# A change to a kernel

A Trainium2 kernel in raw Bass. Each change is traced through the code before it is run; then its result is given, and at the end why.

## The inputs

From the reference program:

~~~python
kernel_name = 'mk_adj_preln_d1_adj_r2_cb8bfc'
_drawn_inputs = setup_inputs
def setup_inputs(seed: int=0):
    np.random.seed(seed)
    _w = jnp.asarray
    def _rec_inputs():
        import jax
        import jax.numpy as jnp
        _gk = jax.random.key(seed)
        x = -0.0002928 + 1 * jax.random.normal(jax.random.fold_in(_gk, 1), (4096, 256), jnp.float32)
        _a = jax.random.bernoulli(jax.random.fold_in(_gk, 2), 0.000976562, (4096, 4096))
        adj = _a.astype(jnp.int32)
        return (x, adj)
    x, adj = _rec_inputs()
    def _L0_gnn_setup():
        import jax, jax.numpy as jnp
        import numpy as np
        N_X, N_NEIGH, D_IN, D_HID, D_OUT = (4096, 4096, 256, 32, 128)
        NEG_BIG = -9000000000000000.0
        key = jax.random.key(seed)
        ks = jax.random.split(key, 16)
        s_in = 1.0 / np.sqrt(D_IN)
        s_hid = 1.0 / np.sqrt(D_HID)
        return {'x': jax.random.normal(ks[0], (N_X, D_IN), jnp.float32), 'neigh': jax.random.normal(ks[1], (N_NEIGH, D_IN), jnp.float32), 'adj': jax.random.randint(ks[2], (N_X, N_NEIGH), 0, 2, jnp.int32), 'Wx1': jax.random.uniform(ks[3], (D_IN, D_HID), jnp.float32, -s_in, s_in), 'bx1': jnp.zeros((D_HID,), jnp.float32), 'Wx2': jax.random.uniform(ks[4], (D_HID, D_HID), jnp.float32, -s_hid, s_hid), 'bx2': jnp.zeros((D_HID,), jnp.float32), 'Wn1': jax.random.uniform(ks[5], (D_IN, D_HID), jnp.float32, -s_in, s_in), 'bn1': jnp.zeros((D_HID,), jnp.float32), 'Wn2': jax.random.uniform(ks[6], (D_HID, D_HID), jnp.float32, -s_hid, s_hid), 'bn2': jnp.zeros((D_HID,), jnp.float32), 'Wv': jax.random.uniform(ks[7], (D_IN, D_OUT), jnp.float32, -s_in, s_in), 'bv': jnp.zeros((D_OUT,), jnp.float32), 'Wfx': jax.random.uniform(ks[8], (D_IN, D_OUT), jnp.float32, -s_in, s_in), 'bfx': jnp.zeros((D_OUT,), jnp.float32)}
    _L0_gnn_all = _L0_gnn_setup()
    _L0_gnn_in = {k: v for k, v in _L0_gnn_all.items() if k in ('neigh', 'Wx1', 'bx1', 'Wx2', 'bx2', 'Wn1', 'bn1', 'Wn2', 'bn2', 'Wv', 'bv', 'Wfx', 'bfx')}
    del _L0_gnn_all
    return {'x': x, 'adj': adj, 'L0_gnn_neigh': _L0_gnn_in['neigh'], 'L0_gnn_Wx1': _L0_gnn_in['Wx1'], 'L0_gnn_bx1': _L0_gnn_in['bx1'], 'L0_gnn_Wx2': _L0_gnn_in['Wx2'], 'L0_gnn_bx2': _L0_gnn_in['bx2'], 'L0_gnn_Wn1': _L0_gnn_in['Wn1'], 'L0_gnn_bn1': _L0_gnn_in['bn1'], 'L0_gnn_Wn2': _L0_gnn_in['Wn2'], 'L0_gnn_bn2': _L0_gnn_in['bn2'], 'L0_gnn_Wv': _L0_gnn_in['Wv'], 'L0_gnn_bv': _L0_gnn_in['bv'], 'L0_gnn_Wfx': _L0_gnn_in['Wfx'], 'L0_gnn_bfx': _L0_gnn_in['bfx']}
def setup_inputs(seed=0):
    import zlib
    import numpy as np
    out = dict(_drawn_inputs(seed))
    spreads = {'L0_gnn_bx1': (0.0, 2.0),
     'L0_gnn_bx2': (0.0, 0.585),
     'L0_gnn_bn1': (0.0, 2.0),
     'L0_gnn_bn2': (0.0, 2.0),
     'L0_gnn_bv': (0.0, 0.1),
     'L0_gnn_bfx': (0.0, 0.1)}
    factors = {'L0_gnn_Wx1': 8.0, 'L0_gnn_Wx2': 8.0, 'L0_gnn_Wn1': 8.0, 'L0_gnn_Wn2': 8.0}
    for name, (base, spread) in spreads.items():
        noise = np.random.default_rng([zlib.crc32(name.encode()), seed]).standard_normal(out[name].shape)
        drawn = base * np.exp(spread * noise) if base else spread * noise
        out[name] = jnp.asarray(drawn.astype(out[name].dtype))
    for name, factor in factors.items():
        out[name] = (out[name] * factor).astype(out[name].dtype)
    return out
~~~

## The kernel

This version passes the check below. Parts that the changes do not touch are left out, as marked.

~~~python
import concourse.bass as bass
from concourse import mybir
from contextlib import ExitStack
def preln_gnn(nc, x, adj, neighT, wide, hidden, out):
    f32, bf16, f16, i32, u32 = (mybir.dt.float32, mybir.dt.bfloat16, mybir.dt.float16, mybir.dt.int32,
                                mybir.dt.uint32)
    ALU = mybir.AluOpType
    ACT = mybir.ActivationFunctionType
    AX = mybir.AxisListType
    P = 128
    N, D = x.shape
    M = adj.shape[1]
    KD = D // P
    R = 4
    G = N // (P * R)
    NT = N // P
    GW = P * R
    H = hidden.shape[0]
    DO = D // 2
    TW = DO + H
    MC = M // P
    Q = M // 512
    BIG = float(2 ** 100)
    EPS = 1e-5
    CELL = 512
    NK = M // CELL
    SEG = 4
    NC = SEG * 8
    NCAND = 3 * NC
    RANKS = 16
    J = 3
    X = RANKS - J
    CH = 2
    E = R * CH
    EXPBITS = 0x7F800000
    ROWBASE = (127 + 9) * 512
    NONE = 8192
    PKX, PKS, PKR, PKQ = 0, X, X + 1, X + 2
    PKW = X + 2 + H
    assert N == M and KD == 2 and CELL * NK == M and NK == 8
    x_v = x.rearrange("(g p r) d -> g p r d", p=P, r=R)
    adj_v = adj.rearrange("(g p r) m -> g p r m", p=P, r=R)
    out_v = out.rearrange("(g p r) d -> g p r d", p=P, r=R)
    PARTS = [[(0, R // 2), (R // 2, R)]] * G
    ROOTS = [(0, 1), (1, 3), (3, 5), (5, 7), (7, 8)]
    ROOTS_BY = [next(n for n, (g0, g1) in enumerate(ROOTS) if g0 <= g < g1) + 1 for g in range(G)]
    PARTS_BY = [sum(len(PARTS[i]) for i in range(g + 1)) for g in range(G)]
    ctx = ExitStack()
    with ctx:
        def sb(name, shape, dt=f32):
            return ctx.enter_context(nc.sbuf_tensor(name, shape, dt))
        def sem(name):
            return ctx.enter_context(nc.semaphore(name))
        table = nc.dram_tensor("table", (M + 1, TW), f32).ap()
        tab_w = table[0:M].rearrange("(g p r) d -> g p r d", p=P, r=R)
        tab_r = table[0:M].rearrange("(c p) d -> p c d", p=P)
        ident = sb("ident", [P, P])
        identb = sb("identb", [P, P], bf16)
        bitdiag = sb("bitdiag", [P, NK, P], bf16)
        before = sb("before", [P, P], bf16)
        ones16 = sb("ones16", [1, P], f16)
        colcode = sb("colcode", [1, CELL], f16)
        onesf = sb("onesf", [P, P])
        onesrow = onesf[0:1, :]
        meanw = sb("meanw", [P, 1])
        colno = sb("colno", [P, CH * P], f16)
        rowno = sb("rowno", [P, P], f16)
        colid = sb("colid", [P, 1])
        negslot = sb("negslot", [P, CH, X])
        nowhere = sb("nowhere", [P, RANKS])
        unused = sb("unused", [P, RANKS])
        halfneg = sb("halfneg", [P, 2 * R])
        wide_all = sb("wide_all", [P, 2 * KD * TW + TW])
        wide_w = {s: wide_all[:, o:o + KD * TW].rearrange("p (k w) -> p k w", k=KD)
                  for s, o in (("n", 0), ("x", KD * TW + TW))}
        bias_n = wide_all[:, KD * TW:KD * TW + TW]
        bias_x = sb("bias_x", [P, TW])
        bias_rows = sb("bias_rows", [P, 2, TW], bf16)
        onesb = sb("onesb", [P, P], bf16)
        hid_w = sb("hid_w", [H, R * H + H + 2])
        w2xT = hid_w[:, 0:R * H]
# ... lines 82 to 88 left out
        vmean = sb("vmean", [1, TW])
        xall = sb("xall", [P, NT, D])
        stats = sb("stats", [P, R, 6])
        meanvar = sb("meanvar", [P, NT, 2])
        vareps = sb("vareps", [P, NT])
        rstd = sb("rstd", [P, NT])
        shift = sb("shift", [P, NT])
        tx = sb("tx", [P, R * H])
        txT = sb("txT", [R * H, P])
        pk = sb("pk", [P, NT, PKW + 1])
        NA = 3
        NB = 3
        adjt = [sb(f"adjt{b}", [P, M], i32) for b in range(NA)]
        bitsall = sb("bitsall", [P, NB, M], bf16)
        bits = [bitsall[:, b, :] for b in range(NB)]
        tab = [t.rearrange("p (r w) -> p r w", r=R) for t in
# ... lines 105 to 107 left out
               [taball[:, b].rearrange("p r w -> p (r w)") for b in range(2)]]
        adjsum = sb("adjsum", [P, NT])
        cand = sb("cand", [P, R, NCAND])
        cand2 = sb("cand2", [P, R, NCAND])
# ... lines 112 to 120 left out
        unmask = [sb(f"unmask{b}", [P, R, RANKS]) for b in range(2)]
        index = [sb(f"index{b}", [P, R, RANKS], u32) for b in range(2)]
        count = sb("count", [P, NT])
        extra = sb("extra", [P, R], bf16)
        ends = sb("ends", [P, NT])
        passed = sb("passed", [P, R, CH * P], f16)
        pick = [sb(f"pick{b}", [P, R, CH * P]) for b in range(2)]
# ... lines 128 to 137 left out
        NCB = 3
        colsall = sb("colsall", [P, NCB, R, J + CH, TW])
        cols = [colsall[:, b] for b in range(NCB)]
        staged = colsall[:].rearrange("p b r j w -> p (b r j w)")[:, 0:NT * D].rearrange("p (g k w) -> p g k w", g=G, k=KD)
        prod = wide_all[:, 0:R * J * H].rearrange("p (r j h) -> p r j h", r=R, j=J)
        prodx = sb("prodx", [P, E, H])
# ... lines 144 to 155 left out
        xprob = sb("xprob", [P, E])
        bad = sb("bad", [P, 2, NT])
        badsum = sb("badsum", [P, 1])
        flag = sb("flag", [1, 1], i32)
        spare = colsall[:].rearrange("p b r j w -> p (b r j w)")
        d_adjt = [adjt[b][:] for b in range(2)]
        L = adjt[2][:].bitcast(f32)
        naT = bitsall[:, 1:NB, :].rearrange("p b m -> p (b m)").bitcast(f32)[0:H + 1, :]
        masked = bits[0]
        V = spare[:, 0:MC * DO].rearrange("p (c d) -> p c d", d=DO)
        na = spare[:, MC * DO:MC * TW].rearrange("p (c h) -> p c h", h=H)
        negpart = [spare[:, MC * TW + 512 * k:MC * TW + 512 * (k + 1)] for k in range(2)]
        PT = [spare[:, MC * TW + 512 * (2 + k):MC * TW + 512 * (3 + k)] for k in range(2)]
        d_q = hgrp[:].rearrange("p r d -> p (r d)")[:, 0:R * (H + 1)].rearrange("p (r h) -> p r h", r=R)
        xag = rowsT[0][0:H + 1, 0, :]
        TAIL = MC * TW + 512 * 4
# ... lines 172 to 178 left out
        psS = [ctx.enter_context(nc.psum_tensor(f"psS{b}", [P, 512], f32)) for b in range(2)]
        psT2 = ctx.enter_context(nc.psum_tensor("psT2", [P, 1024], f32))
        psT = [psT2[:, 512 * k:512 * (k + 1)] for k in range(KD)]
        psW = ctx.enter_context(nc.psum_tensor("psW", [P, 1024], f32))
        psE = ctx.enter_context(nc.psum_tensor("psE", [P, 512], f32))
        psO = ctx.enter_context(nc.psum_tensor("psO", [P, 512], f32))
# ... lines 185 to 200 left out
        NNW, NXW = 1, 3
# ... lines 202 to 230 left out
        bias_ready = sem("bias_ready")
        adj_loaded = [sem(f"adj_loaded{b}") for b in range(NA)]
        adj_read = sem("adj_read")
        searched = sem("searched")
# ... lines 235 to 305 left out
        d_xpose = sem("d_xpose")
        d_pt = [sem(f"d_pt{k}") for k in range(2)]
        d_agg = sem("d_agg")
        d_rinv = sem("d_rinv")
        d_xres = sem("d_xres")
        d_right = sem("d_right")
        d_stored = sem("d_stored")
        pe_gate, dve_gate = sem("pe_gate"), sem("dve_gate")
        NPC = 11
        def tiles(g):
            return slice(R * g, R * (g + 1))
        def groups(g0, g1):
            return slice(R * g0, R * g1)
        def exists(g):
            return 0 <= g < G
        block = ctx.enter_context(nc.Block())
        @block.sync
        def _(sp):
            def load_adj(t):
                if t >= NA:
                    sp.wait_ge(adj_read, t - NA + 1)
                sp.dma_start(adjt[t % NA][:], adj_v[t // R, :, t % R, :]).then_inc(adj_loaded[t % NA], 16)
            def load_x(g):
                sp.dma_start(xall[:, tiles(g), :], x_v[g]).then_inc(x_loaded[g], 16)
            sp.dma_start(wide_all[:, 0:KD * TW + TW], wide[0:P, 0:KD * TW + TW]).then_inc(n_weights_loaded, 16)
            for j in range(1, G, 2):
                sp.dma_start(staged[:, j], neighT[j]).then_inc(n_loaded[j], 16)
            def store(g):
                sp.wait_ge(result_ready, g + 1)
                sp.dma_start(out_v[g], xall[:, tiles(g), :]).then_inc(out_stored, 16)
            load_x(0)
            load_adj(0)
            load_adj(1)
            sp.wait_ge(table_stored[5], 16)
            load_adj(2)
            load_x(1)
            load_adj(3)
            load_x(2)
            for t in range(NA + 1, NT):
                load_adj(t)
                if t in (R, R + 1):
                    load_x(t - 1)
                if t % R == 1 and t >= 2 * R and t // R + 3 < G:
                    load_x(t // R + 3)
                if t >= 17 and t % R == 1:
                    store((t - 17) // R)
            for g in range(R, G):
                store(g)
            sp.wait_ge(flag_ready, 1)
            incomplete = sp.value_load(flag[0:1, 0:1], min_val=0, max_val=1)
            with sp.If(incomplete != 0):
                sp.dma_start(V, tab_r[:, :, 0:DO]).then_inc(d_table, 16)
                sp.dma_start(na, tab_r[:, :, DO:TW]).then_inc(d_table, 16)
                for r in range(2):
                    sp.dma_start(d_adjt[r], adj_v[0, :, r, :]).then_inc(d_adj[r], 16)
                def dense_loads(g, last):
                    sp.wait_ge(d_right, R * g + 1)
                    sp.dma_start(xres, x_v[g, :, :, DO:D]).then_inc(d_xres, 16)
                    for r in range(2, R):
                        sp.wait_ge(d_mask, R * g + r - 1)
                        sp.dma_start(d_adjt[r % 2], adj_v[g, :, r, :]).then_inc(d_adj[r % 2], 16)
                    for r in range(0 if last else 2):
                        sp.wait_ge(d_mask, R * g + r + 3)
                        sp.dma_start(d_adjt[r], adj_v[g + 1, :, r, :]).then_inc(d_adj[r], 16)
                with sp.Fori(0, G - 1) as g:
                    dense_loads(g, False)
                dense_loads(G - 1, True)
            sp.wait_ge(out_stored, 16 * G)
        @block.gpsimd
        def _(pool):
            nfilled = [0]
            def fill(t, v):
                nc.gpsimd.memset(t, v).then_inc(filled, 1)
                nfilled[0] += 1
            def select(m, op, fill_, base, mult=1, step=-1, n=P):
                pool.wait_ge(filled, nfilled[0])
                nc.gpsimd.affine_select(out=m, in_=m, compare_op=op, fill=fill_, base=base,
                                        pattern=[[step, n]], channel_multiplier=mult).then_inc(filled, 1)
                nfilled[0] += 1
            def count_up(t, n, base, mult=0, step=1):
                nc.gpsimd.iota(t, pattern=[[step, n]], base=base, channel_multiplier=mult,
                               allow_small_or_imprecise_dtypes=True).then_inc(consts_ready, 1)
            def add_values(j):
                pool.wait_ge(tab_ready, j + 1)
                pool.wait_ge(vsum_added, j)
                nc.gpsimd.tensor_tensor(vsum, vsum, tab[j][:, :, 0:DO], ALU.add).then_inc(vsum_added, 1)
            def roots(n):
                g0, g1 = ROOTS[n]
                ts = groups(g0, g1)
                pool.wait_ge(var_ready, R * g1)
                nc.gpsimd.tensor_scalar(vareps[:, ts], meanvar[:, ts, 1], EPS, None, ALU.add).then_inc(vareps_ready, 1)
                pool.wait_ge(vareps_ready, n + 1)
                nc.gpsimd.tensor_tensor(rstd[:, ts], vareps[:, ts], halfneg[:, 0:R * (g1 - g0)], ALU.pow).then_inc(rstd_ready, 1)
            def gather(g):
                b = g % NCB
                def own(r):
                    for j in range(J):
                        nc.gpsimd.indirect_dma_start(cols[b][:, r, j, :], None, table[:, :],
                                                     bass.IndirectOffsetOnAxis(ap=index[g % 2][:, r, j:j + 1], axis=0),
                                                     bounds_check=bound, oob_is_err=False).then_inc(gathered[b], 16)
                def others():
                    pool.wait_ge(xindex_ready, g + 1)
                    for e in range(E):
                        if g == G - 1 and e == E - 2:
                            pool.sem_inc(last_rows, 1)
                        nc.gpsimd.indirect_dma_start(cols[b][:, e // CH, J + e % CH, :], None, table[:, :],
                                                     bass.IndirectOffsetOnAxis(ap=xindex[:, e:e + 1], axis=0),
                                                     bounds_check=bound, oob_is_err=False).then_inc(xgathered[b], 16)
                if g >= NCB:
                    pool.wait_ge(mixed, g - NCB + 1)
                for i, (r0, r1) in enumerate(PARTS[g]):
                    if i == 1 and g in (0, 1, 3, 5):
                        roots((0, 1, 3, 5).index(g) + 1)
                    pool.wait_ge(index_ready, PARTS_BY[g] - len(PARTS[g]) + i + 1)
                    for r in range(r0, r1):
                        own(r)
                others()
            fill(ident[:], 0.0)
            select(ident[:], ALU.not_equal, 1.0, 0)
            fill(vsum, 0.0)
            fill(identb[:], 0.0)
            fill(before[:], 1.0)
            fill(nowhere[:], float(2 ** 20))
            fill(unused[:], -BIG)
            select(identb[:], ALU.not_equal, 1.0, 0)
            select(before[:], ALU.is_ge, 0.0, -1, -1, 1)
            count_up(colcode[:], CELL, 0)
            count_up(colno[:], CH * P, 0)
            count_up(rowno[:], P, 1)
            count_up(colid[:], 1, 0, 1)
            nc.gpsimd.iota(negslot[:], pattern=[[P, CH], [-1, X]], base=0, channel_multiplier=0,
                           allow_small_or_imprecise_dtypes=True).then_inc(consts_ready, 1)
            pool.wait_ge(filled, nfilled[0])
            nc.gpsimd.memset(nowhere[:, 0:1], float(M + 257)).then_inc(consts_ready, 1)
            nc.gpsimd.memset(unused[:, 0:1], 0.0).then_inc(consts_ready, 1)
            nc.gpsimd.memset(halfneg[:], -0.5).then_inc(consts_ready, 1)
            nc.gpsimd.memset(vmean[:], 0.0).then_inc(consts_ready, 1)
            nc.gpsimd.memset(ones16[:], 1.0).then_inc(consts_ready, 1)
            nc.gpsimd.memset(spare[:, NT * D:], 0.0).then_inc(consts_ready, 1)
            nc.gpsimd.iota(pk[:, :, PKR:PKR + 1], pattern=[[0, NT]], base=-1, channel_multiplier=-1,
                           allow_small_or_imprecise_dtypes=True).then_inc(consts_ready, 1)
            for j in range(G):
                add_values(j)
                if j == 5:
                    roots(0)
            pool.wait_ge(vmean_copied, 1)
            nc.gpsimd.dma_start(table[M:M + 1, :], vmean[:]).then_inc(mean_stored, 16)
            for j in range(G):
                pool.wait_ge(table_stored[j], 16)
            pool.wait_ge(mean_stored, 16)
            pool.wait_ge(consts_ready, NPC + 1)
            pool.wait_ge(wide_made, G)
            bound = pool.to_reg(M)
# ... lines 459 to 461 left out
        def _(pe):
# ... lines 463 to 475 left out
            def wide_n(j):
                pe.wait_ge(n_loaded[j], 16)
                if j >= 2:
                    pe.wait_ge(tab_ready, j - 1)
                for r in range(R):
                    for k in range(KD):
                        o = 512 * (r // 2) + TW * (r % 2)
                        last = nc.tensor.matmul(psN[j % 2][:, o:o + TW], staged[:, j, k, r * P:(r + 1) * P],
                                                wide_w["n"][:, k, :], start=k == 0, stop=k == KD - 1)
                last.then_inc(wide_made, 1)
            def wide_x(g):
# ... lines 487 to 492 left out
                for r in range(R):
# ... lines 494 to 497 left out
                    for k in range(KD):
                        last = nc.tensor.matmul(psW[:, o:o + TW], rowsT[g % 2][:, k, r * P:(r + 1) * P],
                                                wide_w["x"][:, k, :], start=False, stop=r % 2 == 1 and k == KD - 1)
                last.then_inc(wide_made, 1)
            def turn_tx(g):
                pe.wait_ge(tanh_x, g + 1)
                nc.tensor.transpose(psTx, tx[:], ident[:]).then_inc(tx_turned, 1)
            def make_q(g):
                pe.wait_ge(txT_copied, g + 1)
                nc.tensor.matmul(psQ, onesrow, qb[:].rearrange("p r h -> p (r h)"), start=True, stop=False)
                nc.tensor.matmul(psQ, txT[:], qw[:].rearrange("p r h -> p (r h)"), start=False,
                                 stop=True).then_inc(q_made, 1)
            def prepare():
                nc.tensor.matmul(psPrep, w2xT, w2nT, start=True, stop=True).then_inc(qw_made, 1)
            def prepare_bias():
                pe.wait_ge(qw_ready, 1 + R)
                nc.tensor.matmul(psPrep[0:1, :], b2x, w2nT, start=True, stop=True).then_inc(qw_made, 1)
            def search(t):
                b, c = t % 2, t % NB
                pe.wait_ge(adj_read, t + 1)
                if t >= 2:
                    pe.wait_ge(cells_kept, SEG * (t - 1))
                nc.tensor.matmul(psS[b][:], ones16[:], colcode[:], start=True, stop=False)
                for k in range(NK):
                    last = nc.tensor.matmul(psS[b][:], bitdiag[:, k, :], bits[c][:, k * CELL:(k + 1) * CELL],
                                            start=False, stop=k == NK - 1)
                last.then_inc(searched, 1)
            def place_extra(g):
                pe.wait_ge(extra_ready, PARTS_BY[g])
                if g > 0:
                    pe.wait_ge(got_ready, g)
                else:
                    pe.wait_ge(vmean_copied, 1)
                    pe.wait_ge(qw_ready, 2 + R)
                nc.tensor.matmul(psStart, before[:], extra[:], start=True, stop=True).then_inc(start_made, 1)
            def pick_extra(g):
                pe.wait_ge(pick_ready, R * (g + 1))
                pe.wait_ge(start_copied, g + 1)
                pe.wait_ge(ends_ready, g + 1)
                pe.wait_ge(pkx_ready, PARTS_BY[g])
                pe.wait_ge(q_ready, g + 1)
                for e in range(E):
                    r, c = e // CH, e % CH
                    last = nc.tensor.matmul(psPick[:, e, :], pick[g % 2][:, r, c * P:(c + 1) * P], pk[:, R * g + r, 0:PKW],
                                            start=True, stop=True)
                last.then_inc(picked, 1)
            def spread_scores(g):
                pe.wait_ge(spread_ready, g + 1)
                pe.wait_ge(pickT_ready, g + 1)
                if g > 0:
                    pe.wait_ge(result_ready, g)
                for e in range(E):
                    last = nc.tensor.matmul(psSpread[:, e // CH, :], pickT[g % 2][:, e, :], spread[:, e, :],
                                            start=e % CH == 0, stop=e % CH == CH - 1)
                last.then_inc(spread_made, 1)
            def give_back(g):
                pe.wait_ge(pnorm_ready, g + 1)
                for e in range(E):
                    r, c = e // CH, e % CH
                    last = nc.tensor.matmul(psBack[:, e, :], pick[g % 2][:, r, c * P:(c + 1) * P], pnorm[:, r, J:RANKS],
                                            start=True, stop=True)
                last.then_inc(back_made, 1)
            def mix(g):
                b = g % NCB
                pe.wait_ge(xweighted, g + 1)
                pe.wait_ge(backx_ready, g + 1)
                for e in range(E):
                    r, c = e // CH, e % CH
                    last = nc.tensor.matmul(psMix[:, r, :], pickT[g % 2][:, e, :], cols[b][:, r, J + c, 0:DO],
                                            start=c == 0, stop=c == CH - 1)
                last.then_inc(mixed, 1)
            def check():
                pe.wait_ge(check_step, 6)
                nc.tensor.matmul(psCheck, onesf[:], badsum[:], start=True, stop=True).then_inc(check_sum, 1)
            def warm_up(n):
                pe.wait_ge(qw_ready, 2 + R)
                for k in range(n):
                    nc.tensor.matmul(psO[:], identb[:], bitdiag[:, 0:4, :].rearrange("p k w -> p (k w)"), start=True, stop=True)
            def keep_warm(n):
                pe.wait_ge(cells_kept, SEG * NT)
                for k in range(n):
                    nc.tensor.matmul(psS[0][:], bitdiag[:, k % NK, :], bits[(NT - 1) % NB][:, 0:CELL], start=True, stop=True)
            pe.wait_ge(n_weights_loaded, 16 * NNW)
            for j in range(G):
# ... lines 582 to 608 left out
            for i in range(-1, G):
                f = i + 2
                if i == G - 2:
                    keep_warm(8)
                if i >= 0 and exists(i + 1):
                    place_extra(i + 1)
                if i == G - 2:
                    keep_warm(7)
                if exists(f):
                    search(R * f + 1)
                if i >= 0 and exists(i + 1):
                    pick_extra(i + 1)
                if i == G - 1:
# ... lines 622 to 648 left out
            with pe.If(incomplete != 0):
# ... lines 650 to 658 left out
                with pe.Fori(0, G) as g:
# ... lines 660 to 665 left out
                    for r in range(R):
# ... lines 667 to 673 left out
                        def weights_T(u):
                            pe.wait_ge(d_pt[u % 2], (Q // 2) * t + u // 2 + 1)
                            for c in range(4):
                                last = nc.tensor.transpose(dbank[2 + u % 2][:, c * P:(c + 1) * P],
                                                           L[:, (4 * u + c) * P:(4 * u + c + 1) * P], ident[:])
                            last.then_inc(d_xpose, 1)
# ... lines 680 to 682 left out
                        for u in range(Q):
# ... lines 684 to 686 left out
                            for c in range(4):
                                last = nc.tensor.matmul(dbank[4][:, 0:DO], PT[u % 2][:, c * P:(c + 1) * P], V[:, 4 * u + c, :],
                                                        start=(u == 0 and c == 0), stop=(u == Q - 1 and c == 3))
                        last.then_inc(d_agg, 1)
        @block.scalar
        def _(act):
# ... lines 693 to 696 left out
            act.dma_start(bias_x[:], wide[P, 0:TW].partition_broadcast(P)).then_inc(x_weights_loaded, 16)
            def read_adj(t):
                act.wait_ge(adj_loaded[t % NA], 16 * (t // NA + 1))
                if t >= NB:
                    act.wait_ge(searched, t - NB + 1)
                if t == NB - 1:
                    act.wait_ge(vsum_added, 6)
                    for j in range(3, 6):
                        act.wait_ge(table_stored[j], 16)
                nc.scalar.activation(bits[t % NB], adjt[t % NA][:], ACT.Relu,
                                     accum_out=adjsum[:, t:t + 1]).then_inc(adj_read, 1)
            def copy_T(g):
                act.wait_ge(turned, g + 1)
                if g >= 2:
                    act.wait_ge(wide_made, G + g - 1)
                else:
                    act.wait_ge(vsum_added, g + 2)
                    act.wait_ge(table_stored[g + 1], 16)
                nc.scalar.activation(rowsT[g % 2][:].rearrange("p k w -> p (k w)"), psT2[:], ACT.Copy).then_inc(T_copied, 1)
            def tanh_rows(j):
                act.wait_ge(tab_ready, j + 1)
                nc.scalar.activation(tab[j][:, :, DO:TW], tab[j][:, :, DO:TW], ACT.Tanh).then_inc(tanh_n, 1)
                act.wait_ge(tanh_n, j + 1)
                act.dma_start(tab_w[j], tab[j]).then_inc(table_stored[j], 16)
            def normalise(g):
                act.wait_ge(shift_ready, g + 1)
                act.wait_ge(x_loaded[g], 16)
                if g > 0:
                    act.wait_ge(turned, g)
                else:
                    act.wait_ge(vsum_added, 1)
                    act.wait_ge(table_stored[0], 16)
                for r in range(R):
                    t = R * g + r
                    nc.scalar.activation(hgrp[:, r, :], xall[:, t, :], ACT.Relu, scale=rstd[:, t:t + 1],
                                         bias=shift[:, t:t + 1]).then_inc(h_ready, 1)
            def tanh_hid(g):
                act.wait_ge(left_ready, g + 1)
                if g > 0:
                    act.wait_ge(tx_turned, g)
                nc.scalar.activation(tx[:].rearrange("p (a c h) -> p a c h", a=2, c=2), psW_v[:, :, :, DO:TW],
                                     ACT.Tanh).then_inc(tanh_x, 1)
            def copy_txT(g):
                act.wait_ge(tx_turned, g + 1)
                if g > 0:
                    act.wait_ge(q_made, g)
                nc.scalar.activation(txT[:], psTx, ACT.Copy).then_inc(txT_copied, 1)
            def keep_picked(g):
                act.wait_ge(picked, g + 1)
                if g >= 2:
                    act.wait_ge(prodx_ready, g - 1)
                nc.scalar.activation(got[g % 2][:], psPick, ACT.Copy).then_inc(got_ready, 1)
            def extra_rows(g):
                b = g % 2
                act.wait_ge(got_ready, g + 1)
                if g >= 2:
                    act.wait_ge(mixed, g - 1)
                if g == 1:
                    for j in (6, 7):
                        act.wait_ge(table_stored[j], 16)
                for e in range(E):
                    nc.scalar.activation(pickT[b][:, e, :], rowno[:], ACT.Square, bias=got[b][:, e, PKR:PKR + 1]).then_inc(away_from, 1)
                act.wait_ge(away_from, E * (g + 1))
                nc.scalar.activation(pickT[b], pickT[b], ACT.Relu, bias=1.0, scale=-1.0).then_inc(pickT_ready, 1)
            def exponentials(g):
                act.wait_ge(shifted, g + 1)
                nc.scalar.activation(prob[:], masked_s[:], ACT.Exp).then_inc(exp_ready, 1)
            for j in range(G):
                tanh_rows(j)
                if j == 4:
                    read_adj(0)
            read_adj(1)
            normalise(0)
            copy_T(0)
            read_adj(2)
            tanh_hid(0)
            copy_txT(0)
            read_adj(3)
            read_adj(R)
            normalise(1)
            keep_picked(0)
            read_adj(R + 1)
            for i in range(-1, G):
                f = i + 2
                if exists(f):
                    copy_T(f)
                    read_adj(R * f + 2)
                if i >= 0 and exists(i + 1):
                    keep_picked(i + 1)
                if exists(i + 1):
                    extra_rows(i + 1)
                if exists(i):
                    exponentials(i)
                if exists(f):
                    read_adj(R * f + 3)
                if exists(f + 1):
                    normalise(f + 1)
                    read_adj(R * (f + 1))
                if exists(f):
                    tanh_hid(f)
                    copy_txT(f)
                if exists(f + 1):
                    read_adj(R * (f + 1) + 1)
            act.wait_ge(flag_ready, 1)
            incomplete = act.value_load(flag[0:1, 0:1], min_val=0, max_val=1)
            with act.If(incomplete != 0):
                act.wait_ge(result_ready, G)
                act.sem_inc(d_pt[0], 1)
                act.sem_inc(d_stored, 16)
                with act.Fori(0, G) as g:
                    act.wait_ge(d_qturned, g)
                    nc.scalar.activation(d_q, pk[:, bass.ds(g * R, R), PKQ:PKW + 1], ACT.Copy).then_inc(d_qcopied, 1)
                    act.wait_ge(d_qturned, g + 1)
                    act.wait_ge(d_right, R * g + 1)
                    nc.scalar.activation(xag, dbank[5][0:H + 1, :], ACT.Copy).then_inc(d_xag, 1)
                    for r in range(R):
                        t = R * g + r
                        for q in range(Q):
# ... lines 815 to 828 left out
        def _(dve):
            def table_rows(j):
                dve.wait_ge(wide_made, j + 1)
                if j == 0:
                    dve.wait_ge(n_weights_loaded, 16 * NNW)
                nc.vector.tensor_tensor(tab[j].rearrange("p (a c) w -> p a c w", a=2), psN_v[j % 2],
                                        bias_n.unsqueeze(1).unsqueeze(1).to_broadcast([P, 2, 2, TW]),
                                        ALU.add).then_inc(tab_ready, 1)
            def moments(g):
                dve.wait_ge(x_loaded[g], 16)
                if g > 0:
                    dve.wait_ge(var_ready, R * g)
                for r in range(R):
                    nc.vector.bn_stats(stats[:, r, :], xall[:, R * g + r, :]).then_inc(stats_ready, 1)
                dve.wait_ge(stats_ready, R * (g + 1))
                for r in range(R):
                    nc.vector.bn_aggr(meanvar[:, R * g + r, :], stats[:, r, :]).then_inc(var_ready, 1)
            def shifts(g):
                dve.wait_ge(rstd_ready, ROOTS_BY[g])
                dve.wait_ge(var_ready, R * (g + 1))
                nc.vector.scalar_tensor_tensor(shift[:, tiles(g)], meanvar[:, tiles(g), 0], -1.0, rstd[:, tiles(g)],
                                               ALU.mult, ALU.mult).then_inc(shift_ready, 1)
            def left_half(g):
                dve.wait_ge(wide_made, G + g + 1)
                dve.wait_ge(h_ready, R * (g + 1))
                xl = xall[:, tiles(g), 0:DO].rearrange("p (a c) w -> p a c w", a=2)
                nc.vector.tensor_tensor(xl, psW_v[:, :, :, 0:DO], xl, ALU.add).then_inc(left_ready, 1)
            def keep_q(g):
                dve.wait_ge(q_made, g + 1)
                nc.vector.tensor_copy(pk[:, tiles(g), PKQ:PKW + 1], psQ.rearrange("p (r h) -> p r h", r=R)).then_inc(q_ready, 1)
            def cells(t):
                g, r = t // R, t % R
                dve.wait_ge(searched, t + 1)
                if g > 0 and r == 0:
                    dve.wait_ge(replaced, R * g)
                for s in range(SEG):
                    w = CELL // SEG
                    nc.vector.max(cand[:, r, 8 * s:8 * s + 8], psS[t % 2][:, s * w:(s + 1) * w]).then_inc(cells_kept, 1)
            def rank(g, part):
                r0, r1 = PARTS[g][part]
                n, t0 = r1 - r0, R * g + r0
                q = PARTS_BY[g] - len(PARTS[g]) + part
                dve.wait_ge(cells_kept, SEG * (t0 + n))
                if q > 0:
                    dve.wait_ge(unmask_ready, q)
                for k in range(2):
                    have = cand[:, r0:r1, k * NC:(k + 1) * NC]
                    if k:
                        dve.wait_ge(rest_ready, 2 * q + k)
                    nc.vector.tensor_scalar(topbits[:, r0:r1], have.bitcast(i32), EXPBITS, None, ALU.bitwise_and).then_inc(bits_split, 1)
                    dve.wait_ge(bits_split, 2 * q + k + 1)
                    nc.vector.tensor_tensor(cand[:, r0:r1, (k + 1) * NC:(k + 2) * NC], have, topbits[:, r0:r1].bitcast(f32),
                                            ALU.subtract).then_inc(rest_ready, 1)
                dve.wait_ge(rest_ready, 2 * q + 2)
                for r in range(r0, r1):
                    nc.vector.max(code[:, r, 0:8], cand[:, r, :]).then_inc(ranked, 1)
                for r in range(r0, r1):
                    dve.wait_ge(ranked, 2 * t0 + r - r0 + 1)
                    nc.vector.match_replace(cand2[:, r, :], code[:, r, 0:8], cand[:, r, :], -1.0).then_inc(replaced, 1)
                for r in range(r0, r1):
                    dve.wait_ge(replaced, R * g + r + 1)
                    nc.vector.max(code[:, r, 8:16], cand2[:, r, :]).then_inc(ranked, 1)
            def decode(g, part):
# ... lines 892 to 918 left out
                dve.wait_ge(away_ready, q + 1)
                nc.vector.tensor_tensor(index[b][:, rs], place[:, rs], away[:, rs], ALU.add).then_inc(index_ready, 1)
                nc.vector.tensor_scalar(pk[:, ts, PKX:PKX + X], place[:, rs, J:RANKS], -1.0, float(NONE), ALU.mult,
                                        ALU.add).then_inc(pkx_ready, 1)
            def extra_places(g):
                b = g % 2
                dve.wait_ge(start_made, g + 1)
                nc.vector.tensor_copy(pk[:, tiles(g), PKS], psStart).then_inc(start_copied, 1)
                nc.vector.tensor_tensor(ends[:, tiles(g)], psStart, extra[:], ALU.add).then_inc(ends_ready, 1)
                dve.wait_ge(ends_ready, g + 1)
                if g > 0:
                    dve.wait_ge(pick_ready, R * g)
                for r in range(R):
                    nc.vector.tensor_scalar(passed[:, r, :], colno[:], ends[:, R * g + r:R * g + r + 1], None,
                                            ALU.is_ge).then_inc(passed_ready, 1)
                for r in range(R):
                    dve.wait_ge(passed_ready, R * g + r + 1)
                    nc.vector.scalar_tensor_tensor(pick[b][:, r, :], colno[:], pk[:, R * g + r, PKS:PKS + 1], passed[:, r, :],
                                                   ALU.is_ge, ALU.subtract).then_inc(pick_ready, 1)
# ... lines 938 to 952 left out
            def own_products(g):
                b = g % NCB
                dve.wait_ge(gathered[b], 16 * R * J * (g // NCB + 1))
                nc.vector.tensor_tensor(prod, cols[b][:, :, 0:J, DO:TW],
                                        pk[:, tiles(g), PKQ:PKW].unsqueeze(2).to_broadcast([P, R, J, H]),
                                        ALU.mult).then_inc(prod_ready, 1)
            def own_scores(g):
                b = g % NCB
                own_products(g)
                dve.wait_ge(xgathered[b], 16 * E * (g // NCB + 1))
                nc.vector.tensor_tensor(prodx[:].rearrange("p (r c) h -> p r c h", c=CH), cols[b][:, :, J:J + CH, DO:TW],
                                        got[g % 2][:, :, PKQ:PKW].rearrange("p (r c) h -> p r c h", c=CH),
                                        ALU.mult).then_inc(prodx_ready, 1)
                dve.wait_ge(prod_ready, g + 1)
                nc.vector.tensor_reduce(rawscore[:], prod, AX.X, ALU.add).then_inc(raw_ready, 1)
                dve.wait_ge(prodx_ready, g + 1)
                nc.vector.tensor_reduce(xscore[:], prodx[:], AX.X, ALU.add).then_inc(xscore_ready, 1)
                dve.wait_ge(xscore_ready, g + 1)
                nc.vector.tensor_tensor(spread[:], slot[g % 2][:], xscore[:].unsqueeze(2).to_broadcast([P, E, X]),
                                        ALU.mult).then_inc(spread_ready, 1)
                dve.wait_ge(raw_ready, g + 1)
                nc.vector.tensor_tensor(score[:, :, 0:J], rawscore[:], pk[:, tiles(g), PKW:PKW + 1].to_broadcast([P, R, J]),
                                        ALU.add).then_inc(score_ready, 1)
# ... lines 976 to 988 left out
            def softmax_out(g):
                dve.wait_ge(exp_ready, g + 1)
                nc.vector.tensor_reduce(zsum[:], prob[:], AX.X, ALU.add).then_inc(zsum_ready, 1)
                dve.wait_ge(zsum_ready, g + 1)
                nc.vector.reciprocal(zinv[:], zsum[:]).then_inc(zinv_ready, 1)
                dve.wait_ge(zinv_ready, g + 1)
                nc.vector.tensor_tensor(pnorm[:], prob[:], zinv[:].unsqueeze(2).to_broadcast([P, R, RANKS]),
                                        ALU.mult).then_inc(pnorm_ready, 1)
            def own_sum(g, js):
                b = g % NCB
                dve.wait_ge(pnorm_ready, g + 1)
                dve.wait_ge(h_ready, R * (g + 1))
                for j in js:
                    for r in range(R):
                        if j > 0:
                            dve.wait_ge(own_added, R * (J * g + j - 1) + r + 1)
                        xr = xall[:, R * g + r, DO:D]
                        nc.vector.scalar_tensor_tensor(xr, cols[b][:, r, j, 0:DO], pnorm[:, r, j:j + 1], xr,
                                                       ALU.mult, ALU.add).then_inc(own_added, 1)
            def weigh_extra(g):
                b = g % NCB
                dve.wait_ge(back_made, g + 1)
                nc.vector.tensor_tensor(backx[:], psBack, slot[g % 2][:], ALU.mult).then_inc(backx_ready, 1)
                dve.wait_ge(backx_ready, g + 1)
                nc.vector.tensor_reduce(xprob[:], backx[:], AX.X, ALU.add).then_inc(xprob_ready, 1)
                dve.wait_ge(xprob_ready, g + 1)
                theirs = cols[b][:, :, J:J + CH, 0:DO]
                nc.vector.tensor_tensor(theirs, theirs, xprob[:].rearrange("p (r c) -> p r c", c=CH).unsqueeze(3).to_broadcast([P, R, CH, DO]),
                                        ALU.mult).then_inc(xweighted, 1)
            def result(g):
                dve.wait_ge(mixed, g + 1)
                xr = xall[:, tiles(g), DO:D]
                dve.wait_ge(own_added, R * J * (g + 1))
                nc.vector.tensor_tensor(xr, psMix, xr, ALU.add).then_inc(result_ready, 1)
            def prepare():
                dve.wait_ge(qw_made, 1)
                dve.wait_ge(qw_ready, 1)
                for r in range(R):
                    nc.vector.tensor_copy(qw[r * H:(r + 1) * H, r, :], psPrep[r * H:(r + 1) * H, 0:H + 1]).then_inc(qw_ready, 1)
            def prepare_bias():
                dve.wait_ge(qw_made, 2)
                nc.vector.tensor_copy(qb[:], psPrep[0:1, 0:H + 1].unsqueeze(1).to_broadcast([1, R, H + 1])).then_inc(qw_ready, 1)
# ... lines 1031 to 1037 left out
                dve.wait_ge(bias_ready, 5)
                nc.vector.tensor_tensor(bias_rest[:, 1, :], bias_rest[:, 0, :], bias_part[:, 1, :], ALU.subtract).then_inc(bias_ready, 1)
                dve.wait_ge(bias_ready, 6)
                nc.vector.tensor_copy(bias_part[:, 2, :], bias_rest[:, 1, :]).then_inc(bias_ready, 1)
                dve.wait_ge(bias_ready, 7)
                for i in range(3):
                    nc.vector.tensor_copy(bias_rows[32 * i:32 * i + 1, :, :],
                                          bias_part[32 * i:32 * i + 1, i, :].unsqueeze(1).to_broadcast([1, 2, TW])).then_inc(bias_ready, 1)
            nc.vector.memset(onesf[:], 1.0).then_inc(check_step, 1)
            nc.vector.memset(meanw[:], 1.0 / M).then_inc(check_step, 1)
            nc.vector.memset(qw[:], 0.0).then_inc(qw_ready, 1)
            dve.wait_ge(filled, 2)
            for k in range(NK):
                nc.vector.tensor_scalar(bitdiag[:, k, :], ident[:], float(CELL * 2 ** k), None,
                                        ALU.mult).then_inc(bitdiag_ready, 1)
            nc.vector.memset(onesb[:], 1.0).then_inc(bias_ready, 1)
            nc.vector.memset(bias_rows[:], 0.0).then_inc(bias_ready, 1)
            for j in range(G):
                table_rows(j)
                if j == 4:
                    moments(0)
                if j == 5:
                    shifts(0)
            dve.wait_ge(consts_ready, NPC + 1)
            cells(0)
            prepare()
            dve.wait_ge(mean_made, 1)
            nc.vector.tensor_copy(vmean[:, 0:DO], psMean).then_inc(vmean_copied, 1)
            prepare_bias()
            split_bias()
            cells(1)
            rank(0, 0)
            decode(0, 0)
            left_half(0)
            moments(1)
            cells(2)
            moments(2)
            cells(3)
            shifts(1)
            rank(0, 1)
            keep_q(0)
            decode(0, 1)
            for i in range(-1, G):
                f = i + 2
                if exists(i + 1):
                    extra_places(i + 1)
                if exists(f):
                    cells(R * f)
                if exists(i):
                    own_scores(i)
                if exists(i + 1):
                    extra_index(i + 1)
                if exists(i):
                    softmax_in(i)
                if exists(f):
                    cells(R * f + 1)
                if exists(i):
                    softmax_out(i)
                if exists(i):
                    own_sum(i, range(J if i < G - 1 else J - 1))
                if exists(i + 3):
                    shifts(i + 3)
                if exists(f):
                    if len(PARTS[f]) > 1:
                        rank(f, 0)
                        decode(f, 0)
                    left_half(f)
                    cells(R * f + 2)
                if exists(i):
                    weigh_extra(i)
                if i == G - 1:
                    own_sum(i, [J - 1])
                    dve.wait_ge(check_sum, 1)
                    nc.vector.tensor_scalar(flag[:], psCheck[0:1, :], 0.0, None, ALU.is_gt).then_inc(flag_ready, 1)
                if i == -1:
                    moments(3)
                if exists(i + 5):
                    moments(i + 5)
                if exists(f):
                    cells(R * f + 3)
                if exists(i):
                    result(i)
                if exists(f):
                    rank(f, len(PARTS[f]) - 1)
                    keep_q(f)
                    decode(f, len(PARTS[f]) - 1)
                if i == G - 2:
                    dve.wait_ge(adj_read, NT)
                    nc.vector.tensor_tensor(bad[:, 0, :], adjsum[:], count[:], ALU.not_equal).then_inc(check_step, 1)
                    nc.vector.tensor_scalar(bad[:, 1, :], ends[:], float(CH * P), None, ALU.is_gt).then_inc(check_step, 1)
                    dve.wait_ge(check_step, 4)
                    nc.vector.tensor_reduce(badsum[:], bad[:], AX.XY, ALU.add).then_inc(check_step, 2)
            dve.wait_ge(flag_ready, 1)
            incomplete = dve.value_load(flag[0:1, 0:1], min_val=0, max_val=1)
            with dve.If(incomplete != 0):
                dve.sem_inc(d_leaky, 2)
                dve.sem_inc(d_pt[1], 1)
                dve.sem_inc(d_right, 1)
                dve.sem_inc(d_rinv, 1)
                nc.vector.memset(naT[H:H + 1, :], 1.0).then_inc(d_naT_copied, 1)
                for q in range(Q):
                    dve.wait_ge(d_naT, q + 1)
                    nc.vector.tensor_copy(naT[0:H, q * 512:(q + 1) * 512], dbank[q % 2][0:H, :]).then_inc(d_naT_copied, 1)
                with dve.Fori(0, G) as g:
                    for r in range(R):
                        t = R * g + r
                        dve.wait_ge(d_adj[r % 2], 32 * g + 16 * (r // 2) + 16)
                        nc.vector.tensor_scalar(masked, d_adjt[r % 2], 0.0, -BIG, ALU.is_le, ALU.mult).then_inc(d_mask, 1)
                        for q in range(Q):
                            dve.wait_ge(d_neg, Q * t + q + 1)
                            dve.sem_inc(dve_gate, 1)
                            nc.vector.tensor_tensor_reduce(out=L[:, q * 512:(q + 1) * 512], in0=dbank[q % 2],
# ... lines 1150 to 1168 left out
_WEIGHTS = ["Wx1", "bx1", "Wx2", "bx2", "Wn1", "bn1", "Wn2", "bn2", "Wv", "bv", "Wfx", "bfx"]
def kernel(**inputs):
# ... lines 1171 to 1177 left out
    P, R = 128, 4
    M, D = neigh.shape
    H = Wx1.shape[1]
    neighT = neigh.reshape(M // (P * R), P, R, D // P, P).transpose(0, 4, 3, 2, 1).reshape(M // (P * R), P, D // P, P * R)
    def by_rows(w):
        return w.reshape(D // P, P, -1).transpose(1, 0, 2).reshape(P, -1)
    width = (2 * D // P + 1) * (D // 2 + H)
    wide = np.zeros((P + 1, width), x.dtype)
    wide[:P] = np.concatenate([by_rows(np.concatenate([Wv, Wn1], 1)), np.tile(np.concatenate([bv, bn1]), (P, 1)),
                               by_rows(np.concatenate([Wfx, Wx1], 1))], 1)
    wide[P, :D // 2 + H] = np.concatenate([bfx, bx1])
    hidden = np.concatenate([np.tile(Wx2.T, (1, R)), Wn2.T, bn2[:, None], bx2[:, None]], 1)
    for name, a in (("x", x), ("adj", adj), ("neighT", neighT), ("wide", wide), ("hidden", hidden)):
        a = np.ascontiguousarray(a)
        arrays[name] = a
        args.append(nc.dram_tensor(name, a.shape, mybir.dt.from_np(a.dtype), kind="ExternalInput").ap())
    args.append(nc.dram_tensor("out", arrays["x"].shape, mybir.dt.float32, kind="ExternalOutput").ap())
# ... lines 1195 to 1197 left out
~~~

## The check

Each version is built for the chip and then run in the instruction-level simulator with its race detector on. The run must end, and the outputs must be finite and agree with the reference within bounds. A version can fail by a data race, a semaphore race, a deadlock, NaN or inf, wrong values, a read of memory that it has not written, or a refusal by the build. The simulator fills memory that was never written with NaN and refuses most reads of bytes that still belong to an earlier tile. The race detector takes semaphore waits and drains, with what follows from them, as order. Queue order serves between TensorE's matmuls and transposes, except in the row-tile case below; on another engine it does not order a compute instruction's write after an earlier compute instruction's read, whatever the distance. It also counts as data races, when nothing orders them, two engines on one PSUM bank and 32-partition quadrant, reads included; two matmuls from different row tiles of one tiling mode into one bank and quadrant; and two Pool instructions in which different Q7 cores both read or both write the same 16 partitions, the cores being counted from each operand's start partition. A wait on an engine's compute instruction covers its earlier compute instructions. Most reads of SBUF or PSUM bytes last written under another tensor's name are refused, padding included.

## Change 1, to the kernel above

~~~diff
--- before.py
+++ after.py
@@ -42,7 +42,7 @@
     adj_v = adj.rearrange("(g p r) m -> g p r m", p=P, r=R)
     out_v = out.rearrange("(g p r) d -> g p r d", p=P, r=R)
     PARTS = [[(0, R // 2), (R // 2, R)]] * G
-    ROOTS = [(0, 1), (1, 3), (3, 5), (5, 7), (7, 8)]
+    ROOTS = [(0, 1), (1, 2), (2, 4), (4, 6), (6, 8)]
     ROOTS_BY = [next(n for n, (g0, g1) in enumerate(ROOTS) if g0 <= g < g1) + 1 for g in range(G)]
     PARTS_BY = [sum(len(PARTS[i]) for i in range(g + 1)) for g in range(G)]
     ctx = ExitStack()
@@ -339,17 +339,13 @@
             sp.wait_ge(table_stored[5], 16)
             load_adj(2)
             load_x(1)
-            load_adj(3)
-            load_x(2)
-            for t in range(NA + 1, NT):
+            for t in range(NA, NT):
                 load_adj(t)
-                if t in (R, R + 1):
-                    load_x(t - 1)
+                if t in (R, R + 1, R + 2):
+                    load_x(t - 2)
                 if t % R == 1 and t >= 2 * R and t // R + 3 < G:
                     load_x(t // R + 3)
-                if t >= 17 and t % R == 1:
-                    store((t - 17) // R)
-            for g in range(R, G):
+            for g in range(G):
                 store(g)
             sp.wait_ge(flag_ready, 1)
             incomplete = sp.value_load(flag[0:1, 0:1], min_val=0, max_val=1)
@@ -414,11 +410,13 @@
                 if g >= NCB:
                     pool.wait_ge(mixed, g - NCB + 1)
                 for i, (r0, r1) in enumerate(PARTS[g]):
-                    if i == 1 and g in (0, 1, 3, 5):
-                        roots((0, 1, 3, 5).index(g) + 1)
+                    if i == 1 and g in (0, 3, 5):
+                        roots({0: 1, 3: 3, 5: 4}[g])
                     pool.wait_ge(index_ready, PARTS_BY[g] - len(PARTS[g]) + i + 1)
                     for r in range(r0, r1):
                         own(r)
+                if g == 0:
+                    roots(2)
                 others()
             fill(ident[:], 0.0)
             select(ident[:], ALU.not_equal, 1.0, 0)
@@ -774,8 +772,8 @@
             read_adj(3)
             read_adj(R)
             normalise(1)
+            read_adj(R + 1)
             keep_picked(0)
-            read_adj(R + 1)
             for i in range(-1, G):
                 f = i + 2
                 if exists(f):
@@ -1071,7 +1069,6 @@
             left_half(0)
             moments(1)
             cells(2)
-            moments(2)
             cells(3)
             shifts(1)
             rank(0, 1)
@@ -1083,6 +1080,9 @@
                     extra_places(i + 1)
                 if exists(f):
                     cells(R * f)
+                if i == -1:
+                    moments(2)
+                    moments(3)
                 if exists(i):
                     own_scores(i)
                 if exists(i + 1):
@@ -1109,8 +1109,6 @@
                     own_sum(i, [J - 1])
                     dve.wait_ge(check_sum, 1)
                     nc.vector.tensor_scalar(flag[:], psCheck[0:1, :], 0.0, None, ALU.is_gt).then_inc(flag_ready, 1)
-                if i == -1:
-                    moments(3)
                 if exists(i + 5):
                     moments(i + 5)
                 if exists(f):
~~~

### Trace

**Step 1. The hunks.**
- `ROOTS`: new groups (0,1), (1,2), (2,4), (4,6), (6,8). This alters `ROOTS_BY`, the `roots` slices and the `rstd_ready` thresholds.
- Sync: `load_x(2)`, `load_x(3)` and `load_x(4)` now follow `load_adj(4)`, `load_adj(5)` and `load_adj(6)`. Every `store` moves behind all adjacency loads.
- Pool: `roots(1)` and `roots(2)` run in `gather(0)`, `roots(3)` in `gather(3)`, `roots(4)` in `gather(5)`.
- Scalar: `read_adj(5)` moves ahead of `keep_picked(0)`.
- Vector: `moments(2)` and `moments(3)` both move to i = -1, after `cells(4)`. They use `stats`, `meanvar` and `var_ready`.

**Step 2. Constants.** N = 4096, R = 4, G = 8, NT = 32. Each group has two parts, so `PARTS_BY[g]` = 2(g+1). `ROOTS_BY` was [1,2,2,3,3,4,4,5]; it becomes [1,2,3,3,4,4,5,5]. `roots(n)` waits for `var_ready` ≥ 4·g1, which gives 4, 8, 16, 24, 32. The widest new group covers 2 groups, 8 columns, and `halfneg` holds 2R = 8, so the slice fits. The call order is 0, 1, 2, 3, 4, so `vareps_ready` ≥ n+1 still counts properly.

**Step 3. Sync loads.** Is each x group loaded exactly once? Groups 0 and 1 are explicit. t = 4, 5, 6 give groups 2, 3, 4, and t = 9, 13, 17 give 5, 6, 7. All eight are covered, each on its own `x_loaded[g]`. Moving `load_adj(3)` into the loop keeps `adj_read` ≥ 1. The stores wait `result_ready` ≥ g+1 and nothing in the main path waits on `out_stored` before the end, so the delay closes no cycle.

**Step 4. Scalar swap.** Can `read_adj(5)` now block `keep_picked(0)`? It waits `adj_loaded[2]` ≥ 32 and `searched` ≥ 3. `normalise(1)` just before it waits `shift_ready` ≥ 2, hence `shifts(1)`, which follows `cells(3)` on Vector, which waits `searched` ≥ 4. `load_adj(5)` waits `adj_read` ≥ 3, met by `read_adj(2)`. Both conditions are met without `keep_picked(0)`. `bits[2]` was last read by search(2), covered by `searched` ≥ 3.

**Step 5. Moved moments.** `moments(2)` waits `var_ready` ≥ 8 before it overwrites `stats`, and `moments(3)` waits ≥ 12. Each then waits for its own `stats_ready`, so `stats` is ordered in both directions. `x_loaded[3]` depends on `adj_read` ≥ 3 and comes early enough. `moments(4)` at the end of i = -1 waits `var_ready` ≥ 16, which is in order too.

**Step 6. Pool, gather(0).** Part 0 waits `index_ready` ≥ 1, from `decode(0, 0)`. `roots(1)` then waits `var_ready` ≥ 8, from `moments(1)`, which precedes `shifts(1)` on Vector. After part 1 (`index_ready` ≥ 2), `roots(2)` waits `var_ready` ≥ 16. That comes from `moments(3)`, which Vector issues after `cells(4)` and ahead of `extra_index(0)`. `others()` of group 0 needs `extra_index(0)`, so nothing `roots(2)` waits for lies behind `others()`. `shifts(2)` at i = -1 needs `rstd_ready` ≥ 3, which `roots(2)` supplies; `shifts(3)` at i = 0 needs 3 as well. This portion closes.

**Step 7. Pool, gather(3), against shifts(4).** Vector at i = 1 has f = 3. The printed order in that trip is:
`if exists(i + 3): shifts(i + 3)`, then `if exists(f):` with `rank(f, 0)` and `decode(f, 0)`.
So `shifts(4)` stands ahead of `decode(3, 0)` on the Vector queue. It runs `dve.wait_ge(rstd_ready, ROOTS_BY[g])` with `ROOTS_BY[4]` = 4, so `roots(3)` must have finished.

Where does Pool call `roots(3)`? By `roots({0: 1, 3: 3, 5: 4}[g])`, in `gather(3)` at i == 1. The first trip of that part loop, i = 0, must finish first: `pool.wait_ge(index_ready, PARTS_BY[g] - len(PARTS[g]) + i + 1)` = 8 - 2 + 0 + 1 = 7.

Who raises `index_ready` to 7? `decode` adds one at each call: `decode(0,0)` makes 1, `decode(0,1)` 2, `decode(1,·)` 3 and 4 at i = -1, `decode(2,·)` 5 and 6 at i = 0. The seventh is `decode(3, 0)`, at i = 1, behind `shifts(4)`.

Some lines of `decode` are left out, but its printed increment and Pool's threshold agree on one per part.

**Step 8. Is there an escape?** `rstd_ready` is incremented only in `roots`. By i = 1 Pool has done `roots(0)`, `roots(1)`, `roots(2)`, so the count is 3. Vector waits for 4, and Pool for `index_ready` 7 while it holds 6. Vector's instructions behind the wait cannot run, and Pool's part 1 cannot begin. Each waits for the other on every schedule. `var_ready` plays no part: `moments(5)` is issued at i = 0.

Does the old grouping have the same shape? There, `ROOTS_BY[4]` = 3 and `roots(2)` sat in `gather(1)` after `index_ready` ≥ 3, from `decode(1, 0)` at i = -1, two trips before `shifts(4)`. For `shifts(5)` at i = 2 the old threshold was 4, with `roots(3)` in `gather(3)` behind `decode(3, 0)` at i = 1, one trip earlier. The new group boundary at 4 takes that trip away.

**Step 9. Remaining place.** `shifts(6)` at i = 3 now needs `rstd_ready` ≥ 5, from `roots(4)` in `gather(5)`, behind `index_ready` ≥ 11 from `decode(5, 0)`, in the same trip i = 3 and after `shifts(6)`. The same cycle would recur, were it reached.

**Step 10. Forecast.** The loads, the scalar swap, the `stats` reuse and the first three root groups close. The cycle between Vector's `shifts(4)` and Pool's `gather(3)` is certain and needs no particular timing. Before it, no unordered access was found. The version is expected to stop in trip i = 1 with Vector on `rstd_ready` and Pool on `index_ready`: a deadlock.

Verdict before the run: it deadlocks (chance of passing: 3 in 100).

### Result

The version deadlocked.

~~~text
DeadlockException: Deadlock detected!
simulate(): machine quiescent with 5 timeline(s) still parked — deadlock:
  Core 0: DVE waits for PL, PL waits for DVE.
  The program has branches, so an instruction said to be still to come may never run.
  Core 0: DVE is stuck at I-3590 (EventSemaphore, just before kernel.py:847): rstd_ready (Sem143) is 3 and must be >= 4. PL I-383 (TensorTensor, kernel.py:394) would add 1, but comes 7 instructions after I-374, where PL is stuck; 1 more instruction would add to it.
  Core 0: PL is stuck at I-374 (DMACopy, kernel.py:399): index_ready (Sem169) is 6 and must be >= 7. DVE I-3631 (TensorTensor, kernel.py:918) would add 1, but comes 25 instructions after I-3590, where DVE is stuck; 9 more instructions would add to it.
  Core 0: SP is stuck at I-102 (DMACopy, kernel.py:327): adj_read (Sem156) is 16 and must be >= 17. ACT I-2467 (Activation, kernel.py:704) would add 1, but comes 6 instructions after I-2460, where ACT is stuck; 15 more instructions would add to it.
  Core 0: PE is stuck at I-1005 (EventSemaphore, just before kernel.py:564): xweighted (Sem212) is 1 and must be >= 2. DVE I-3646 (TensorTensor, kernel.py:1014) would add 1, but comes 35 instructions after I-3590, where DVE is stuck; 6 more instructions would add to it.
  Core 0: ACT is stuck at I-2460 (EventSemaphore, just before kernel.py:729): shift_ready (Sem144) is 4 and must be >= 5. DVE I-3591 (TensorScalarPtr, kernel.py:847) would add 1, but comes 1 instruction after I-3590, where DVE is stuck; 3 more instructions would add to it.
~~~

## Trying a fix

Steps 7 and 8 found this: DVE is parked in `shifts(4)` with `rstd_ready` 3 of 4, PL before part 1 of `gather(3)` with `index_ready` 6 of 7. Both late root calls, step 9's included, can run one group earlier, behind `decode(2, 0)` and `decode(4, 0)`.

~~~diff
--- before.py
+++ after.py
@@ -411,6 +411,6 @@
                     pool.wait_ge(mixed, g - NCB + 1)
                 for i, (r0, r1) in enumerate(PARTS[g]):
-                    if i == 1 and g in (0, 3, 5):
-                        roots({0: 1, 3: 3, 5: 4}[g])
+                    if i == 1 and g in (0, 2, 4):
+                        roots({0: 1, 2: 3, 4: 4}[g])
                     pool.wait_ge(index_ready, PARTS_BY[g] - len(PARTS[g]) + i + 1)
                     for r in range(r0, r1):
~~~

`roots(3)` waits for `var_ready` 24 from `moments(5)` in trip 0, before `shifts(4)`; `roots(4)` waits for 32 from `moments(7)` in trip 2, before `shifts(6)`. Neither `moments` call needs the Pool work queued behind these roots. Call order and counts stay the same. The main risk is a fault in left-out lines or in later trips, which the deadlock hid; the printed waits show none. Chance of passing: 92 in 100.

The patched version passed the check.

The run confirms that the moved root calls break the cycle, and step 9's `shifts(6)` is now passed too; the patched version was not run on a chip. The patch cures the fault by placement and adds no wait. It gives up the change's later slots for two calls, while Pool's part 1 of groups 2 and 4 already stood behind the decodes that follow `moments(5)` and `moments(7)`. The other hunks passed together; none was run alone. In the failing run PL was parked at the wait of part 0 of `gather(3)` (i = 0, threshold 7), so part 0's own rows were not gathered either.

## Why change 1 failed

The rule is in the code: each queue issues in order, so two waits lock when the increment each needs stands behind the other's wait. Before the change, `roots(2)` in `gather(1)` served `shifts(4)`, and `roots(3)` in `gather(3)` served only from `shifts(5)`, a trip later; that distance was the protection. A chip would hang likewise (not run); the Trainium skill's page on debugging hangs lists unsatisfiable semaphore waits among the causes.

The trace in hindsight. The forecast was right; steps 7 and 8 decided it. Step 5 places one call wrongly: "`moments(4)` at the end of i = -1" is issued mid-trip, before `cells(7)`, `rank`, `keep_q` and `decode`; its threshold of 16 is right. Step 7 rested on the printed increment of a partly left-out `decode`; the message's nine further increments after the seventh fit the sixteen calls. Step 9's second cycle was not reached in the failing run; the patched version has no such cycle, since `roots(4)` moved to `gather(4)`.

To carry over. When a change regroups work that one queue issues between waits on another queue, recompute for every consumer the threshold it waits for, and check that the producer's call, with the waits ahead of it and in it, needs nothing that is issued behind that consumer's wait, directly or through another queue.
